# Transformer layer: causal attention beside a top-two routed mixture of experts

A Trainium2 kernel in Tile, and a series of changes to it. Each change is traced through the code, then its result is given.

The kernel normalizes eight blocks of 512 tokens, transposes them into `xnT`, and feeds both causal attention and a mixture of experts with one shared expert. Queries and keys are split into high and low parts, stored to DRAM and brought back by `fetch` into `qs` and `ks`; `look` finds row maxima `AHEAD` steps before `weigh` takes the exponentials, and `put_shift` writes the negated maxima into spare rows of `qs`. Expert work is a generator advanced by `extra()`, routing is another advanced by `some_routing()`, and smaller pieces are queued by step with `due` and run by `side` and `behind`. `manual_schedule` names PE, DVE, ACT and SP, and the framework derives its waits from the reads and writes that the code has issued so far, so a reader must come after its writer in the code. Tiles of one tag share a pool's slots, and `early.close()` returns the routing buffers before the later pools are opened.

## The inputs

The reference program's inputs, by name, type and shape:

~~~text
L0_attn_x: float32 [8, 512, 128]
L0_attn_W1: float32 [128, 384]
L0_attn_b1: float32 [384]
L0_attn_Wp: float32 [128, 128]
L0_attn_bp: float32 [128]
L0_ffn_gate_w: float32 [8, 128]
L0_ffn_expert_gate: float32 [8, 352, 128]
L0_ffn_expert_up: float32 [8, 352, 128]
L0_ffn_expert_down: float32 [8, 128, 352]
L0_ffn_shared_gate: float32 [352, 128]
L0_ffn_shared_up: float32 [352, 128]
L0_ffn_shared_down: float32 [128, 352]
~~~

## The kernel

This version passes the check below. Parts that the changes do not touch are left out, as marked.

~~~python
from contextlib import ExitStack, nullcontext
from functools import partial
import concourse.bass as bass
import concourse.tile as tile
from concourse import mybir
from concourse.bass import ds, ts
from concourse.masks import make_identity
from concourse._compat import with_exitstack
F32 = mybir.dt.float32
I32 = mybir.dt.int32
BF16 = mybir.dt.bfloat16
F32R = mybir.dt.float32r
AF = mybir.ActivationFunctionType
ALU = mybir.AluOpType
AX = mybir.AxisListType
PSUM = bass.MemoryType.PSUM
PE = mybir.EngineType.PE
SP = mybir.EngineType.SP
DVE = mybir.EngineType.DVE
ACT = mybir.EngineType.Activation
DRAM = bass.MemoryType.DRAM
SYNC = mybir.DependencyInfo(mybir.DependencyClass.Sync, mybir.DependencyReason.DATA)
P = 128
B, S, E = 8, 512, 128
H, D = 16, 8
NC = S // P
NT = B * NC
NG = H // 4
HH = H // 2
HP = HH // 2
NU = 3
NV = 2
AHEAD = 9
NE = 8
FF = 352
NF = 3
FP = NF * P
TOPK = 2
NP = TOPK * NT * P
BLK = P
MB = 2
FIRST = 13
LAST = (13, 14, 15)
PAIR = MB * BLK
NB = (NP // BLK + NE - 1 + MB - 1) // MB * MB
PURE = NP // PAIR
MIXED = NB - PURE * MB
ROW = E + TOPK
PIECE = 8
FILL = 2
BUSY = 22
PLACES = TOPK * NT * P
EPS = 1e-5
MASKED = -1e30
WHOLE = 1.5 * 2.0**23
LEAST = -3e38
QK = 4 * D
SIDE = 64
HALF = 16
# ... lines 60 to 75 left out
):
    nc = tc.nc
    const = ctx.enter_context(tc.tile_pool(name="const", bufs=1))
    ctx.enter_context(tc.manual_schedule(engines={PE, DVE, ACT, SP}))
    eps_sb = const.tile([P, 1], F32, name="eps_sb")
    nc.vector.memset(eps_sb, EPS)
    x_sb = const.tile([P, NT, E], F32, name="x_sb")
    w1q_sb = const.tile([E, P], F32, name="w1q_sb")
    w1k_sb = const.tile([E, P], F32, name="w1k_sb")
    bq_sb = const.tile([P, 1], F32, name="bq_sb")
    bk_sb = const.tile([P, 1], F32, name="bk_sb")
    w1v_sb = const.tile([E, H * D], F32, name="w1v_sb")
    bv_sb = const.tile([P, H, D], F32, name="bv_sb")
    gate_sb = const.tile([E, 32], F32, name="gate_sb")
    nc.vector.memset(gate_sb, 0.0)
    ws_sb = const.tile([P, 3 * FP], F32, name="ws_sb")
    wp_sb = const.tile([E, E], F32, name="wp_sb")
    bp_sb = const.tile([P, E], F32, name="bp_sb")
    def load_x(b):
        nc.sync.dma_start(x_sb[:, ts(b, NC), :], x[b].rearrange("(p c) e -> p c e", c=NC))
    root = const.tile([P, 1], F32, name="root")
    nc.scalar.activation(root, eps_sb, AF.Sqrt)
    load_x(0)
    nc.sync.dma_start(w1q_sb, w1q)
    nc.sync.dma_start(w1k_sb, w1k)
    nc.scalar.dma_start(gate_sb[:, :NE], gate_w)
    nc.scalar.dma_start(bq_sb, bq)
# ... lines 103 to 105 left out
    nc.scalar.dma_start(bv_sb.rearrange("p h d -> p (h d)"), bv.to_broadcast([P, H * D]))
    nc.sync.dma_start(ws_sb, w_exp[NE])
    for b in range(2, B):
        load_x(b)
    ident = const.tile([P, P], F32, name="ident")
    make_identity(nc, ident)
    v_ext = []
    for i in range(NV):
        t = const.tile([P, NC, H, 32], F32, name=f"v_ext{i}")
        v_ext.append(t)
    qs = const.tile([P, NU, HP, S], F32R, name="qs")
    ks = const.tile([P, NU, HP, S], F32R, name="ks")
    fills = const.tile([3, P], F32, name="fills")
    nc.vector.memset(fills, 1.0)
    nc.vector.memset(fills[:1], 0.0)
    def constant_rows(t, rows):
        for at_ in (QK, SIDE + QK):
            flat = t[at_ : at_ + rows].rearrange("p u i (c s) -> p (u i c) s", s=P)
            nc.sync.dma_start(
                flat.bitcast(F32),
                fills[:rows].unsqueeze(1).to_broadcast([rows, NU * HP * NC, P]),
            )
    mask_q = const.tile([P, P], BF16, name="mask_q")
# ... lines 129 to 133 left out
    eye_2 = const.tile([P, 2, P], BF16, name="eye_2")
    mask_q2 = const.tile([P, 2, P], BF16, name="mask_q2")
    mask_k2 = const.tile([P, 2, P], BF16, name="mask_k2")
# ... lines 137 to 146 left out
    for t in v_ext:
        nc.gpsimd.memset(t, 0.0)
        for u in range(2):
            nc.gpsimd.memset(t[:, :, ts(u, HH), u * HALF + D : u * HALF + D + 1], 1.0)
    ones16 = const.tile([P, P], BF16, name="ones16")
    nc.gpsimd.memset(ones16, 1.0)
    before = const.tile([P, P], BF16, name="before")
# ... lines 154 to 158 left out
    count_i = const.tile([P, NB], I32, name="count_i")
    nc.gpsimd.iota(count_i, pattern=[[1, NB]], base=0, channel_multiplier=0)
    upto = const.tile([P, NE, NE], F32, name="upto")
# ... lines 162 to 166 left out
    tops = const.tile([P, 2, 2, NC], F32, name="tops")
    nc.vector.memset(tops, LEAST)
    diag = const.tile([P, 2, 2, NC], F32, name="diag")
    xnT = const.tile([E, NT * P], F32, name="xnT")
    own_p = const.tile([P, 1], F32, name="own_p")
# ... lines 172 to 174 left out
    upto_p = const.tile([P, P], BF16, name="upto_p")
# ... lines 176 to 178 left out
    token = const.tile([P, NB], I32, name="token")
    goal = const.tile([P, NB], I32, name="goal")
    second = const.tile([P, 2, NB], F32, name="second")
    expert = const.tile([P, PURE + MIXED], I32, name="expert")
    dram1 = ctx.enter_context(tc.tile_pool(name="dram1", bufs=1, space=DRAM))
    table = dram1.tile([NT * P, ROW], F32, name="table")
    results = dram1.tile([PLACES, E], F32, name="results")
    def pool(name, bufs, **kw):
        return ctx.enter_context(tc.tile_pool(name=name, bufs=bufs, **kw))
    dram = pool("scratch", 2, space=DRAM)
    qk = pool("qk", 1)
    at = pool("at", 2)
    pr = pool("prob", 4)
    hid = pool("hid", 2)
# ... lines 193 to 197 left out
    def misc(shape, name, dtype=F32):
        return mi_ps.tile(shape, dtype, tag="mi", name=name)
    a_sb, in_dram, parts_of = {}, {}, {}
    def in_order(v):
        return v.rearrange("e (p c) -> e c p", c=NC)
    ordered = {}
    def put_in_order(b, tiles):
        o = at.tile([E, S], F32, name="ordered")
        nc.scalar.copy(in_order(o), tiles.rearrange("e (c p) -> e c p", p=P))
        ordered[b] = o
    def project_qk(b, i):
        if i == 0:
            p_new = qk.tile([P, 2, 2, S], F32R, name="parts")
            parts_of[b] = p_new
        parts = parts_of[b]
        w, bias = ((w1q_sb, bq_sb), (w1k_sb, bk_sb))[i]
        ps = misc([P, S], "qk_ps")
        nc.tensor.matmul(ps, lhsT=w, rhs=ordered[b], start=True, stop=True)
        nc.scalar.activation(parts[:, i, 0, :], ps, AF.Identity, bias=bias)
        nc.vector.scalar_tensor_tensor(
            parts[:, i, 1, :], ps, bias, parts[:, i, 0, :].bitcast(F32), ALU.add, ALU.subtract
        )
        return partial(store_qk, b, i)
    def store_qk(b, i):
        parts = parts_of[b]
        name = "qk"[i]
        for half in range(2):
            to = dram.tile([2, SIDE, S], F32, name=f"d{name}{half}")
            nc.sync.dma_start(
                to.rearrange("r p s -> p r s"), parts[ts(half, SIDE), i].bitcast(F32)
            )
            in_dram.setdefault((b, half), []).append(to.rearrange("r (d h) s -> r d h s", h=HH))
    def project_v(b):
        ps = misc([P, NC, H, D], "v_ps")
        for c in range(NC):
            nc.tensor.matmul(
                ps[:, c].rearrange("p h d -> p (h d)"),
                lhsT=ordered[b][:, ts(c, P)], rhs=w1v_sb, start=True, stop=True,
            )
        for u in range(2):
            nc.vector.tensor_tensor(
                v_ext[b % NV][:, :, ts(u, HH), ds(u * HALF, D)], ps[:, :, ts(u, HH)],
                bv_sb[:, ts(u, HH)].unsqueeze(1).to_broadcast([P, NC, HH, D]), ALU.add,
            )
    def fetch(u):
        from_q, from_k = in_dram[divmod(u, 2)]
        for t in range(2):
            for a in range(2):
                at_ = SIDE * t + 2 * D * a
                nc.sync.dma_start(
                    ks[at_ : at_ + 2 * D, u % NU].bitcast(F32),
                    from_k[:, :, t::2].rearrange("r d h s -> (r d) h s"),
                )
                if a == 0:
                    nc.sync.dma_start(
                        qs[at_ : at_ + 2 * D, u % NU].bitcast(F32),
                        from_q[:, :, t::2].rearrange("r d h s -> (r d) h s"),
                    )
                else:
                    for r in range(2):
                        d = nc.sync.dma_start(
                            qs[at_ + D * r : at_ + D * r + D, u % NU].bitcast(F32),
                            from_q[1 - r, :, t::2],
                        )
        return d.ins
    def rows_of(n, jj, rows):
        u, i, t = n // 2 % NU, n % 2 * 2 + jj // 2, jj % 2
        at_ = slice(SIDE * t, SIDE * t + rows)
        return qs[at_, u, i, :], ks[at_, u, i, :]
    def mask_half(out_, t, k, mask):
        nc.tensor.matmul(
            out_, lhsT=eye_2[ts(t, SIDE), k], rhs=mask, start=False, stop=True,
            skip_group_check=True,
        )
    TILES = [("wide", 0), ("wide", 2), ("mixed", 0), ("mixed", 2), ("half", 0)]
    NTILES = len(TILES)
    def fill(n, kind, j, bare, spare):
        ps = m_ps.tile([P, 2, S], F32, name="sc") if spare else w_ps.tile([P, 2, S], F32, name="scT")
        def part(out_, jj, width, first):
            q, k = rows_of(n, jj, QK + 3)
            i = NC - width // P
            nc.tensor.matmul(
                out_, lhsT=k[:, ts(i, P)], rhs=q[:, i * P :], start=first, stop=True,
                skip_group_check=True,
            )
        if kind == "half":
            blocks = [(u * 2 * P, 2 * P) for u in range(2)]
        else:
            blocks = [(0, S)] if kind == "wide" else [(0, 3 * P), (3 * P, P)]
        for at_, width in blocks:
            for t in range(2):
                jj = (at_ // P if kind == "half" else j) + t
                part(ps[:, t, at_ : at_ + width], jj, width, at_ == 0)
        if not bare:
# ... lines 292 to 296 left out
    MASKED_TILES = (0, 2)
    ahead = []
    def prepare(n, i):
        ps = m_ps.tile([P, 2, S], F32, name="sc")
        if i in MASKED_TILES:
            nc.scalar.copy(
                ps.rearrange("p t (b k) -> p (t b) k", k=P),
                mask_q.unsqueeze(1).to_broadcast([P, 2 * NC, P]),
            )
        ahead.append(ps)
    def peak_scores(n, i):
        ready_ = bool(ahead)
        ps = ahead.pop() if ready_ else m_ps.tile([P, 2, S], F32, name="sc")
        def part(at_, jj, c, key, count, start):
            q, k = rows_of(n, jj, QK + 1 if n else QK)
            nc.tensor.matmul(
                ps[:, jj % 2, ts(at_, P) if count == 1 else ds(at_ * P, count * P)],
                lhsT=q[:, ts(c, P)], rhs=k[:, key * P : (key + count) * P],
                start=start, stop=True, skip_group_check=True,
            )
# ... lines 317 to 319 left out
        elif i in MASKED_TILES:
            blocks = [(c, j, c, c, 1, not ready_ and c == 0) for c in range(NC)]
        else:
            blocks = [(0, j, 3, 0, 3, True), (3, j, 1, 0, 1, False)]
        for at_, jj, *rest in blocks:
# ... lines 325 to 334 left out
    def maxima(n, i):
# ... lines 336 to 341 left out
        elif i in MASKED_TILES:
            nc.vector.tensor_reduce(
                diag[:, :, i // 2, :], ps.rearrange("p t (b k) -> p t b k", k=P), AX.X, ALU.max
            )
        else:
            nc.vector.tensor_reduce(tops[:, :, i // 2, 3], ps[:, :, : 3 * P], AX.X, ALU.max)
            nc.vector.tensor_reduce(tops[:, :, i // 2, 1], ps[:, :, 3 * P :], AX.X, ALU.max)
    def shift_parts(n):
        top = at.tile([P, 2, 2 * NC], F32, name="row_max")
        nc.vector.tensor_tensor(
            top.rearrange("p t (i c) -> p t i c", c=NC), tops, diag, ALU.max
        )
        parts = at.tile([P, 2, 2, 2 * NC], F32R, name="m_parts")
        hi, lo = parts[:, :, 0], parts[:, :, 1]
        nc.vector.tensor_scalar_mul(hi, top, -1.0)
        nc.vector.scalar_tensor_tensor(lo, top, -1.0, hi.bitcast(F32), ALU.mult, ALU.subtract)
        return parts
    def shift(n, parts):
        ps = misc([32, P], "mT_ps")
        nc.tensor.transpose(
            ps, parts.rearrange("p t r m -> p (t r m)").bitcast(F32), ident
        )
        mT = at.tile([32, P], F32R, name="mT")
        nc.vector.tensor_copy(mT, ps)
        return partial(put_shift, n, mT)
    def put_shift(n, mT):
        for t in range(2):
            row = SIDE * t + QK + 1
            nc.sync.dma_start(
                qs[row : row + 2, n // 2 % NU, ts(n % 2, 2), :].rearrange(
                    "r i (c s) -> r (i c) s", s=P
                ).bitcast(F32),
                mT[ts(t, 16)].bitcast(F32),
            )
    masked = []
    def on_pool():
        return tc.issue_after(masked[-1]) if masked else nullcontext()
    def weigh(n, kind, j, by_pool, spare):
        ps = fill(n, kind, j, by_pool, spare)
        pT = pr.tile([P, 2, S], F32, name="pT")
        nc.scalar.activation(pT, ps, AF.Exp, scale=D**-0.5)
        if by_pool:
            if kind == "half":
                diagonals = [pT.rearrange("p t (u k) -> p (t u) k", u=2)[:, :, :P]]
            else:
                diagonals = [pT[:, :, :P]] + ([pT[:, :, 3 * P :]] if kind == "mixed" else [])
            for d in diagonals:
                m = nc.gpsimd.affine_select(
                    out=d, in_=d, pattern=[[0, d.shape[1]], [1, P]], compare_op=ALU.is_ge,
                    fill=0.0, base=0, channel_multiplier=-1,
                )
                masked.append(m.ins)
        return pT
    def attend(n, tiles, av):
        b, g = divmod(n, NG)
        def add(jj, c, weights):
            at_ = HH * (g % 2) + 4 * (g // 2) + jj
            nc.tensor.matmul(
                av[32 * jj : 32 * jj + 32, c * P :], lhsT=v_ext[b % NV][:, c, at_, :],
                rhs=weights, start=(c == 0 and g % 2 == 0), stop=(c == NC - 1 and g % 2 == 1),
                skip_group_check=True,
            )
        heads = [(j + t, pT[:, t]) for _, j, pT in reversed(tiles) for t in range(2)]
        kind = tiles[0][0]
        if kind == "wide":
            for jj, w in heads:
                add(jj, 0, w)
        elif kind == "mixed":
            for jj, w in heads:
                add(jj, 1, w[:, : 3 * P])
            for jj, w in heads:
                add(jj, 3, w[:, 3 * P :])
        else:
            for t, w in heads:
                for u in range(2):
                    add(2 * u + t, 2, w[:, ts(u, 2 * P)])
    group_sums = {}
    def evacuate(n, av):
        o_sb = at.tile([P, S], F32, name="o_sb")
        nc.scalar.copy(o_sb, av)
        group_sums[n] = o_sb
    def divide(n):
# ... lines 424 to 426 left out
        for c in range(NC):
            nc.tensor.transpose(ot[:, c].rearrange("p j s -> p (j s)"), o_sb[:, ts(c, P)], ident)
        rden = at.tile([P, NC, 4, 2, 1], F32, name="rden")
        sums = ot.rearrange("p c j (u s) -> p c j u s", u=2)
# ... lines 431 to 434 left out
        if g == 1:
            a_new = at.tile([P, NC, E], F32, name="a_new")
# ... lines 437 to 442 left out
    def turn(b):
        ps = misc([E, S], "aT_ps")
        for c in range(NC):
            nc.tensor.transpose(ps[:, ts(c, P)], a_sb[b][:, c, :], ident)
        nc.scalar.copy(xnT[:, ts(home(b), S)].rearrange("e (c p) -> e c p", p=P), in_order(ps))
    def home(b):
        return b % (LAST[0] * MB // NC)
    def offset(b):
        xb = x_sb[:, ts(b, NC), :]
        with on_pool():
            nc.gpsimd.tensor_tensor(xb, xb, bp_sb.unsqueeze(1).to_broadcast([P, NC, E]), ALU.add)
    def join(b):
        ps = misc([P, NC, E], "p_ps")
        for c in range(NC):
            nc.tensor.matmul(
                ps[:, c], lhsT=xnT[:, ts(home(b) * NC + c, P)], rhs=wp_sb, start=True, stop=True
            )
        xb = x_sb[:, ts(b, NC), :]
        nc.vector.tensor_tensor(xb, ps, xb, ALU.add)
# ... lines 462 to 467 left out
    def load_weights(k, c):
        if k >= len(stream) or stream[k][0] == "shared":
            return
        j = stream[k][1]
        if j < PURE and c:
            return
        j = j if j < PURE else PURE + MB * (j - PURE) + c
        e = nc.sync.value_load(expert[0:1, j : j + 1], min_val=0, max_val=NE - 1)
        w = later_pools["wexp"].tile([P, 3 * FP], F32, name="w")
        nc.sync.dma_start(w, w_exp[ds(e, 1)].rearrange("o p f -> p (o f)"))
        weights.setdefault(k, []).append(w)
    def load_slots(k):
# ... lines 480 to 482 left out
        s = later_pools["inp"].tile([P, MB, ROW], F32, name="s")
# ... lines 484 to 491 left out
    def turn_slots(k):
        kind, j = stream[k]
        if kind == "shared":
            turned[k] = [ws_sb], xnT[:, ts(j, PAIR)]
            return
        s = held[k]
        ps = misc([E, PAIR], "s_ps")
        for c in range(MB):
            nc.tensor.transpose(ps[:, ts(c, P)], s[:, c, :E], ident)
        sT = later_pools["turned"].tile([E, PAIR], F32, name="sT")
        nc.scalar.copy(sT, ps)
        turned[k] = weights[k], sT
    def choose_weights(k):
        kind, j = stream[k]
        if kind == "shared":
            return
        w_own = later_pools["scales"].tile([P, MB, 2], F32, name="w_own")
        wide = second[:, :, ts(j, MB)].rearrange("p i c -> p c i")
        nc.vector.tensor_tensor(w_own, held[k][:, :, E:], wide, ALU.mult)
        scales[k] = later_pools["scales"].tile([P, MB, 1], F32, name="scale")
        nc.vector.tensor_tensor(scales[k], w_own[:, :, :1], w_own[:, :, 1:], ALU.add)
    def chunk(k, f):
        w, sT = turned[k]
        if f == 0:
            h_new = hid.tile([P, NF, PAIR], F32, name="h")
# ... lines 517 to 526 left out
        th = res.tile([P, PAIR], F32, name="th")
        nc.scalar.activation(th, gu[:, 0], AF.Tanh, scale=0.5)
        nc.vector.scalar_tensor_tensor(th, th, 1.0, gu[:, 0], ALU.add, ALU.mult)
        nc.vector.tensor_tensor(h[:, f], gu[:, 1], th, ALU.mult)
    placed = []
    to_place = []
    def place_rows(at_, o):
        with on_pool():
            d = nc.gpsimd.indirect_dma_start(
                results, bass.IndirectOffsetOnAxis(ap=goal[:, at_ : at_ + 1], axis=0), o, None,
                bounds_check=PLACES - 1, oob_is_err=False,
            )
        if placed:
            tc.declare_no_dep(d.ins, group="places", reason="no two results share a place")
        tc.add_to_no_dep_group("places", d.ins)
        placed.append(d.ins)
    def down(k, c):
        kind, j = stream[k]
# ... lines 545 to 547 left out
        for f in range(NF):
            nc.tensor.matmul(
                y, lhsT=h[:, f, ts(c, P)], rhs=w[c % len(w)][:, ds(2 * FP + f * P, P)],
                start=(f == 0), stop=(f == NF - 1),
            )
        if kind == "routed":
            at_ = MB * j + c
            o = res.tile([P, E], F32, name="o")
            nc.scalar.activation(o, y, AF.Identity, scale=scales[k][:, c])
            to_place.append(partial(place_rows, at_, o))
        else:
            xb = x_sb[:, j * MB + c, :]
            nc.vector.scalar_tensor_tensor(xb, y, 0.5, xb, ALU.mult, ALU.add)
# ... lines 561 to 564 left out
    def experts():
        turn_slots(0)
        turn_slots(1)
        for k in range(len(stream)):
            load_slots(k + 3)
            yield partial(chunk, k, 0), [partial(down, k - 1, 0)] if k else []
            yield partial(chunk, k, 1), (
                [partial(down, k - 1, 1)] if k else []
            ) + [partial(choose_weights, k)]
            load_weights(k + 2, 0)
            yield partial(chunk, k, 2), [partial(turn_slots, k + 2)] if k + 2 < len(stream) else []
            load_weights(k + 2, 1)
        yield None, [partial(down, len(stream) - 1, c) for c in range(MB)]
    def gather(i, b):
        with on_pool():
            d = nc.gpsimd.dma_start(
                x_sb[:, ts(b, NC), :],
                results[ts(i * B + b, S)].rearrange("(p c) e -> p c e", c=NC),
                accum_op=ALU.add,
            )
        for o in placed:
            tc.add_manual_dep(d.ins, o.name, SYNC, reason="any block may hold these tokens")
# ... lines 587 to 595 left out
    def due(step, f, to=None):
        (ready if to is None else to).setdefault(step, []).append(f)
    def look(t):
        n, i = divmod(t, NTILES)
        maxima(n, i)
        if i == NTILES - 1:
            return lambda: due(t - AHEAD + 1, partial(shift, n, shift_parts(n)))
        return lambda: None
    def side(step, most):
        for f in ready.pop(step, []):
            then(step, f())
        for _ in range(most):
            if aside:
                aside.pop(0)()
    def behind(step):
        for f in behind_all.pop(step, []):
            then(step, f())
    def then(step, more):
        if more is not None:
            due(step + 1, more)
    through = []
    def extra():
        do, more = next(beside, (None, []))
        if do is None and not more:
            through.append(True)
        if do is not None:
            do()
        aside.extend(more)
    early = ExitStack()
    hot_pool = early.enter_context(tc.tile_pool(name="hot", bufs=3))
    ro = early.enter_context(tc.tile_pool(name="router", bufs=1))
    ln = early.enter_context(tc.tile_pool(name="ln", bufs=2))
    rows = ro.tile([P, NT, ROW], F32, name="rows")
    count = ro.tile([P, PURE + 2 * MIXED], F32, name="count")
    count16 = ro.tile([P, NB], BF16, name="count16")
# ... lines 631 to 634 left out
    logits = ro.tile([P, NT, NE], F32, name="logits")
    same_expert = ro.tile([P, NE, NT], BF16, name="same_expert")
    nc.gpsimd.memset(same_expert, 1.0)
    nc.gpsimd.memset(same_expert[:, :, :1], 0.0)
    same_tile = ro.tile([P, NT, NE], F32, name="same_tile")
    nc.gpsimd.memset(same_tile, 1.0)
    nc.gpsimd.memset(same_tile[:, :, :1], 0.0)
    full_at = ro.tile([P, NT * P // BLK], F32, name="full_at")
    nc.gpsimd.tensor_scalar_mul(full_at, count16[:, : NT * P // BLK], float(BLK))
    rstd = ro.tile([P, NT], F32, name="rstd")
    less = ro.tile([P, NT], F32, name="less")
    stats = ro.tile([P, NT, 6], F32, name="stats")
    var = ro.tile([P, NT], F32, name="var")
    mean = ro.tile([P, NT], F32, name="mean")
    def measure(t0, t1):
        for t in range(t0, t1):
            nc.vector.bn_stats(stats[:, t], x_sb[:, t, :])
    def scale(b0, b1):
        these = slice(b0 * NC, b1 * NC)
        n = (b1 - b0) * NC
        v, r, l, m = var[:, these], rstd[:, these], less[:, these], mean[:, these]
        st = stats[:, these]
        a = ln.tile([P, n], F32, name=f"a{n}")
        if b0 < 2:
            eng = nc.vector
            eng.tensor_tensor(a, st[:, :, 1], st[:, :, 4], ALU.subtract)
            eng.tensor_tensor(v, st[:, :, 2], st[:, :, 5], ALU.add)
            eng.scalar_tensor_tensor(a, a, 0.25, a, ALU.mult, ALU.mult)
            eng.scalar_tensor_tensor(v, v, 1.0 / E, a, ALU.mult, ALU.add)
            nc.scalar.activation(a, v, AF.Sqrt, bias=eps_sb)
            eng.tensor_tensor(m, st[:, :, 1], st[:, :, 4], ALU.add)
            eng.reciprocal(r, a)
            eng.scalar_tensor_tensor(l, m, -0.5, r, ALU.mult, ALU.mult)
            return
        eng = nc.gpsimd
        eng.tensor_tensor(a, st[:, :, 1], st[:, :, 4], ALU.subtract)
        eng.tensor_tensor(m, st[:, :, 1], st[:, :, 4], ALU.add)
        eng.tensor_tensor(v, st[:, :, 2], st[:, :, 5], ALU.add)
        eng.tensor_tensor(a, a, a, ALU.mult)
        eng.tensor_scalar(v, v, 1.0 / E, EPS, ALU.mult, ALU.add)
        eng.tensor_scalar_mul(a, a, 0.25)
        eng.tensor_tensor(v, v, a, ALU.add)
        eng.tensor_scalar(
            r.bitcast(I32), v.bitcast(I32), -0.5, float(0x5F3759DF), ALU.mult, ALU.add
        )
        for _ in range(3):
            eng.tensor_tensor(a, r, r, ALU.mult)
            eng.tensor_tensor(a, a, v, ALU.mult)
            eng.tensor_scalar(a, a, -0.5, 1.5, ALU.mult, ALU.add)
            eng.tensor_tensor(r, r, a, ALU.mult)
        eng.tensor_scalar_mul(m, m, -0.5)
        eng.tensor_tensor(l, m, r, ALU.mult)
    def norm(b):
        for c in range(NC):
            t = b * NC + c
            if c % 2:
                nc.scalar.activation(
                    rows[:, t, :E], x_sb[:, t, :], AF.Identity,
                    bias=less[:, t : t + 1], scale=rstd[:, t : t + 1],
                )
            elif b > 1:
                nc.gpsimd.tensor_scalar(
                    rows[:, t, :E], x_sb[:, t, :], rstd[:, t : t + 1], less[:, t : t + 1],
                    ALU.mult, ALU.add,
                )
            else:
                nc.vector.scalar_tensor_tensor(
                    rows[:, t, :E], x_sb[:, t, :], rstd[:, t : t + 1],
                    less[:, t : t + 1].to_broadcast([P, E]), ALU.mult, ALU.add,
                )
    def turn_rows(b):
        tp = misc([E, S], "tp")
        for c in range(NC):
            nc.tensor.transpose(tp[:, ts(c, P)], rows[:, b * NC + c, :E], ident)
        if b:
            nc.scalar.copy(xnT[:, ts(b, S)], tp)
        else:
            put_in_order(b, tp)
            nc.vector.tensor_copy(xnT[:, ts(b, S)], tp)
    def gates(b0):
        ps = misc([P, S], "lgT")
        for i in range(4):
            nc.tensor.matmul(
                ps[ts(i, 32)], lhsT=gate_sb, rhs=xnT[:, ts(b0 + i, S)], start=True, stop=True,
                skip_group_check=True,
            )
        lgT = at.tile([P, S], F32, tag="o_sb", name="lgT_sb")
        nc.scalar.copy(lgT, ps)
        return partial(turn_gates, b0, lgT)
    def turn_gates(b0, lgT):
        lg = misc([P, NC, 4, 32], "lg")
        for c in range(NC):
            nc.tensor.transpose(lg[:, c].rearrange("p i e -> p (i e)"), lgT[:, ts(c, P)], ident)
        nc.scalar.copy(
            logits[:, b0 * NC : (b0 + 4) * NC].rearrange("p (i c) e -> p c i e", c=NC),
            lg[:, :, :, :NE],
        )
    def spread(v):
        return v.unsqueeze(2).to_broadcast([P, NT, NE])
    def route():
        def flat(v):
            return v.rearrange("p a b -> p (a b)")
        lmax = ro.tile([P, NT], F32, name="lmax")
        nc.vector.tensor_reduce(lmax, logits, AX.X, ALU.max)
        prob = ro.tile([P, NT, NE], F32, name="prob")
        hots = ro.tile([P, TOPK, NT, NE], F32, name="hots")
        equal = ro.tile([P, NT, NE], F32, name="equal")
        nth = ro.tile([P, NT, NE], F32, name="nth")
        left, tops = logits, [lmax]
        for i in range(TOPK):
            if i:
                rest = ro.tile([P, NT, NE], F32, tag="rest", name="rest")
# ... lines 747 to 750 left out
                top = ro.tile([P, NT], F32, name=f"top{i}")
# ... lines 752 to 770 left out
        second_p = ro.tile([P, NT], F32, name="second_p")
        nc.vector.tensor_tensor(second_p, tops[1], lmax, ALU.subtract)
        both = ro.tile([P, NE, NT], BF16, name="both")
# ... lines 774 to 778 left out
        run = ro.tile([P, NE, NT], BF16, name="run")
# ... lines 780 to 782 left out
        place, total_ps = sums_ps[:, :NT], sums_ps[:, NT]
        nc.tensor.matmul(
            flat(place), lhsT=ones16, rhs=run.rearrange("p e t -> p t e"), start=True, stop=False
        )
        nc.tensor.matmul(
            flat(place), lhsT=before, rhs=both.rearrange("p e t -> p t e"), start=False, stop=True
        )
        nc.tensor.matmul(total_ps, lhsT=ones16, rhs=run[:, :, NT - 1], start=True, stop=True)
        psum = ro.tile([P, NT], F32, name="psum")
        nc.vector.tensor_reduce(psum, prob, AX.X, ALU.add)
        nc.vector.reciprocal(psum, psum)
        total = ro.tile([P, NE], F32, name="total")
        nc.vector.tensor_copy(total, total_ps)
        placed_in = ro.tile([P, NT, NE], F32, name="placed_in")
        nc.scalar.copy(placed_in, place)
        yield
        most = NT * P // BLK
        over = ro.tile([P, NE, most], F32, tag="rest", name="over")
# ... lines 801 to 804 left out
        own = ro.tile([P, 2, NE], F32, name="own")
        blocks = ro.tile([P, 2, NE], F32, name="blocks")
# ... lines 807 to 812 left out
        sums = ro.tile([P, 2, NE, NE], F32, name="sums")
# ... lines 814 to 818 left out
        ends = ro.tile([P, 2, NE], F32, name="ends")
        nc.vector.tensor_reduce(ends, sums, AX.X, ALU.add)
        alone_at = ro.tile([P, 1], F32, name="alone_at")
        nc.vector.tensor_scalar_max(alone_at, ends[:, 0, NE - 1 :], float(PURE * MB))
        nc.vector.tensor_scalar(ends[:, 1], ends[:, 1], alone_at, None, ALU.add)
        starts = ro.tile([P, 2, NE], F32, name="starts")
        nc.vector.tensor_tensor(starts, ends, own, ALU.subtract)
        apart = ro.tile([P, NE], F32, name="apart")
        paired = ro.tile([P, NE], F32, name="paired")
        where = ro.tile([P, NT, NE], F32, name="where")
        def every(v):
            return v.unsqueeze(1).to_broadcast([P, NT, NE])
# ... lines 831 to 845 left out
        own_sum = ro.tile([P, TOPK, NT], F32, name="own_sum")
        nc.vector.tensor_reduce(own_sum, hots, AX.X, ALU.add)
        slot = ro.tile([P, TOPK * NT], I32, name="slot")
        nc.vector.tensor_copy(slot, flat(own_sum))
        yield
        pos_i = ro.tile([P, TOPK * NT], I32, name="pos_i")
        blk_i = ro.tile([P, TOPK * NT], I32, name="blk_i")
        nc.vector.tensor_scalar(pos_i, slot, BLK - 1, None, ALU.bitwise_and)
        nc.vector.tensor_scalar(blk_i, slot, 7, None, ALU.logical_shift_right)
        pos = ro.tile([P, TOPK * NT], F32, name="pos")
        blk = ro.tile([P, TOPK * NT], BF16, name="blk")
# ... lines 857 to 860 left out
        wsum = ro.tile([P, NT], F32, name="wsum")
        nc.vector.scalar_tensor_tensor(wsum, psum, 1e-20, second_p, ALU.add, ALU.add)
        nc.vector.reciprocal(wsum, wsum)
        for i, p_ in enumerate((psum, second_p)):
            nc.vector.scalar_tensor_tensor(
                rows[:, :, E + i], p_, 0.5, wsum, ALU.mult, ALU.mult
            )
        to_table = table.rearrange("(b p c) e -> p b c e", p=P, c=NC)
        found = ro.tile([P, 2, NB], F32, name="found")
# ... lines 870 to 872 left out
        def compare(m):
            these = ts(m, PIECE)
            def over(v):
                return v[:, these].unsqueeze(2).to_broadcast([P, PIECE, NB])
            what = hot_pool.tile([P, 2, PIECE, NB], BF16, name="what")
# ... lines 878 to 881 left out
            there = hot_pool.tile([P, PIECE, P], BF16, name="there")
# ... lines 883 to 889 left out
        def own(m):
            nc.scalar.activation(whats[m][:, 1], whats[m][:, 0], AF.Identity, scale=own_p)
        def gather_up(m):
            sums_of = misc([P, 2, NB], "sums_of")
            for t in range(PIECE):
                nc.tensor.matmul(
                    sums_of, lhsT=theres[m][:, t], rhs=whats[m][:, :, t], start=(t == 0),
                    stop=(t == PIECE - 1),
                )
            nc.vector.tensor_tensor(found, found, sums_of, ALU.add)
        listed = PURE + 2 * MIXED
        done = ro.tile([P, listed, NE], F32, name="done")
        def compare_ends():
            for i, these in enumerate((slice(0, listed - MIXED), slice(listed - MIXED, listed))):
                shape = [P, these.stop - these.start, NE]
                nc.vector.tensor_tensor(
                    done[:, these], count[:, these].unsqueeze(2).to_broadcast(shape),
                    ends[:, i].unsqueeze(1).to_broadcast(shape), ALU.is_ge,
                )
        def count_ends():
            which = ro.tile([P, listed], F32, name="which")
            nc.vector.tensor_reduce(which, done, AX.X, ALU.add)
            last = which[:, PURE : PURE + MIXED]
            nc.vector.tensor_tensor(last, last, which[:, PURE + MIXED :], ALU.add)
            past = ro.tile([P, MIXED], F32, name="past")
            nc.vector.tensor_scalar(
                past, count[:, PURE + MIXED :], alone_at, -float(NE), ALU.is_ge, ALU.mult
            )
            nc.vector.tensor_tensor(last, last, past, ALU.add)
            nc.vector.tensor_scalar_min(expert, which[:, : PURE + MIXED], float(NE - 1))
        experts_of = (compare_ends, count_ends)
        for m in range(pieces + 2):
# ... lines 922 to 925 left out
            if m < pieces:
                if m % 2 == 0:
                    two = PIECE // NC
                    nc.sync.dma_start(
                        to_table[:, ts(m // 2, two)],
                        rows[:, ts(m // 2, PIECE)].rearrange("p (b c) e -> p b c e", c=NC),
                    )
                compare(m)
            else:
                experts_of[m - pieces]()
            yield
        turn_, part = found[:, 0], found[:, 1]
        inverse = ro.tile([P, NB], F32, name="inverse")
# ... lines 939 to 942 left out
        number = ro.tile([P, NB], F32, name="number")
        chunk_i = ro.tile([P, NB], I32, name="chunk_i")
        nc.vector.tensor_scalar_add(chunk_i, turn_, float(NC - 1))
        nc.vector.tensor_scalar(chunk_i, chunk_i, NC - 1, None, ALU.bitwise_and)
        chunk_of = ro.tile([P, NB], F32, name="chunk_of")
# ... lines 948 to 951 left out
        absent = ro.tile([P, NB], F32, name="absent")
# ... lines 953 to 958 left out
        )
        nc.vector.tensor_scalar(token, number, -float(P), 0.0, ALU.add, ALU.max)
    routing = route()
    done_routing = []
    def some_routing():
        if not done_routing and next(routing, "end") == "end":
            done_routing.append(True)
            early.close()
            later_pools["wexp"] = pool("wexp", 3 * MB)
            later_pools["inp"] = pool("inp", 6)
            later_pools["turned"] = pool("turned", 3)
            later_pools["scales"] = pool("scales", 4)
    measure(0, NC)
    scale(0, 1)
    norm(0)
    turn_rows(0)
    then_q = project_qk(0, 0)
    then_k = project_qk(0, 1)
    then_q()
    then_k()
    fetch(0)
    constant_rows(ks, 3)
    constant_rows(qs, 1)
    measure(NC, 2 * NC)
    scale(1, 2)
    norm(1)
    measure(2 * NC, 4 * NC)
    scale(2, 4)
    project_v(0)
    extra()
    turn_rows(1)
    extra()
    side(-99, 2)
    measure(4 * NC, B * NC)
    scale(4, B)
    norm(2)
    norm(3)
    for b in range(2, 2 + FILL):
        extra()
        side(-99, 2)
        turn_rows(b)
    fetch(1)
    nc.sync.dma_start(wp_sb, wp)
    nc.sync.dma_start(bp_sb, bp.to_broadcast([P, E]))
    due(-AHEAD, partial(gates, 0))
    for at_, b in ((-AHEAD, 4), (2 - AHEAD, 6)):
        due(at_, partial(norm, b))
        due(at_ + 1, partial(turn_rows, b))
        due(at_ + 1, partial(norm, b + 1))
        due(at_ + 2, partial(turn_rows, b + 1))
    due(5 - AHEAD, partial(gates, 4))
    for b in range(1, B):
        at_ = 5 * NG * (b - 1)
        first = {1: 1, 2: 19}.get(b, at_ - 5)
        due(first - 1, partial(put_in_order, b, xnT[:, ts(b, S)]), behind_all)
        due(first, partial(project_qk, b, 0), behind_all)
        due(first + (1 if b < 3 else 2), partial(project_qk, b, 1), behind_all)
        due(at_ + (8 if b > 1 else 3), partial(project_v, b), behind_all)
    routed = -2
    alone = set(range(3, 21, 2))
    for t in range(AHEAD):
        parts_then = look(t)
        extra()
        parts_then()
        if t - AHEAD >= routed:
            some_routing()
        side(t - AHEAD, 2)
        behind(t - AHEAD)
    for n in range(B * NG):
        b, g = divmod(n, NG)
        waiting = []
        for i, (kind, j) in enumerate(TILES):
            step = n * NTILES + i
            if i == 1 and n % 2 == 1 and (n + 3) // 2 < 2 * B:
                fetch((n + 3) // 2)
            by_pool = step >= BUSY and len(placed) < NB
            spare = step >= total_steps - AHEAD + 1 and step % 2 == 1
            waiting.append((kind, j, weigh(n, kind, j, by_pool, spare)))
            while to_place:
                to_place.pop(0)()
            parts_then = look(step + AHEAD) if step + AHEAD < total_steps else lambda: None
            if step not in alone:
                extra()
            parts_then()
            if done_routing and step + AHEAD + 1 < total_steps:
                prepare(*divmod(step + AHEAD + 1, NTILES))
            if step >= routed:
                some_routing()
            side(step, 2)
            for f in late:
                f()
            behind(step)
            late = []
            if i == 1 and g % 2 == 0:
                av = av_ps.tile([P, S], F32, name="av")
# ... lines 1054 to 1070 left out
    for f in late:
        f()
    for step in sorted(set(ready) | set(behind_all)):
        for f in ready.pop(step, []) + behind_all.pop(step, []):
            more = f()
            if more is not None:
                more()
    for b in range(B):
        nc.sync.dma_start(out[b].rearrange("(p c) e -> p c e", c=NC), x_sb[:, ts(b, NC), :])
_OUT = (B, S, E)
def _lay_out(inp):
# ... lines 1082 to 1085 left out
    def by_dim(v):
        halves = v.reshape(*v.shape[:-2], 2, HH, D)
        return np.swapaxes(halves, -1, -2).reshape(*v.shape[:-2], D * H)
    def experts(name):
        return np.concatenate([a[f"L0_ffn_expert_{name}"], a[f"L0_ffn_shared_{name}"][None]], axis=0)
    def by_parity(v):
        return v.reshape(-1, NG // 2, 2, 4 * D).swapaxes(1, 2).reshape(-1, H * D)
# ... lines 1093 to 1111 left out
def kernel(**inputs):
# ... lines 1113 to 1116 left out
    args = [
        nc.dram_tensor(k, v.shape, mybir.dt.from_np(v.dtype), kind="ExternalInput").ap()
        for k, v in arrays.items()
    ]
    args.append(nc.dram_tensor("out_0_dram", _OUT, F32, kind="ExternalOutput").ap())
# ... lines 1122 to 1126 left out
~~~

## The check

Each version is built for the chip and then run in the instruction-level simulator with its race detector on. The run must end, and the outputs must be finite and agree with the reference within bounds. A version can fail by a data race (a PSUM bank conflict among them), a semaphore race, a deadlock, NaN or inf, wrong values, a read of memory that it has not written, or a refusal by the build. The simulator fills memory that was never written with NaN and refuses most reads of bytes that still belong to an earlier tile. Tile gives a tile its slot at its first write; tiles of one tag take their slots in the order in which the code first writes them, while other ready work may be reordered; a deadlock over slots is found when the kernel is built.

## Change 1, to the kernel above

~~~diff
--- before.py
+++ after.py
@@ -239,9 +239,10 @@
                 v_ext[b % NV][:, :, ts(u, HH), ds(u * HALF, D)], ps[:, :, ts(u, HH)],
                 bv_sb[:, ts(u, HH)].unsqueeze(1).to_broadcast([P, NC, HH, D]), ALU.add,
             )
-    def fetch(u):
+    def fetch(u, i0=0, i1=HP):
         from_q, from_k = in_dram[divmod(u, 2)]
         for t in range(2):
+            heads = slice(t + 2 * i0, min(t + 2 * i1, HH), 2)
             for a in range(2):
                 at_ = SIDE * t + 2 * D * a
                 nc.sync.dma_start(
@@ -250,16 +251,15 @@
                 )
                 if a == 0:
                     nc.sync.dma_start(
-                        qs[at_ : at_ + 2 * D, u % NU].bitcast(F32),
-                        from_q[:, :, t::2].rearrange("r d h s -> (r d) h s"),
+                        qs[at_ : at_ + 2 * D, u % NU, i0:i1].bitcast(F32),
+                        from_q[:, :, heads].rearrange("r d h s -> (r d) h s"),
                     )
                 else:
                     for r in range(2):
-                        d = nc.sync.dma_start(
-                            qs[at_ + D * r : at_ + D * r + D, u % NU].bitcast(F32),
-                            from_q[1 - r, :, t::2],
+                        nc.sync.dma_start(
+                            qs[at_ + D * r : at_ + D * r + D, u % NU, i0:i1].bitcast(F32),
+                            from_q[1 - r, :, heads],
                         )
-        return d.ins
     def rows_of(n, jj, rows):
         u, i, t = n // 2 % NU, n % 2 * 2 + jj // 2, jj % 2
         at_ = slice(SIDE * t, SIDE * t + rows)
@@ -704,13 +704,18 @@
                 )
     def turn_rows(b):
         tp = misc([E, S], "tp")
+        if b:
+            for c in range(NC):
+                nc.tensor.transpose(tp[:, ts(c, P)], rows[:, b * NC + c, :E], ident)
+            nc.scalar.copy(xnT[:, ts(b, S)], tp)
+            return
+        turned_ = in_order(tp)
         for c in range(NC):
-            nc.tensor.transpose(tp[:, ts(c, P)], rows[:, b * NC + c, :E], ident)
-        if b:
-            nc.scalar.copy(xnT[:, ts(b, S)], tp)
-        else:
-            put_in_order(b, tp)
-            nc.vector.tensor_copy(xnT[:, ts(b, S)], tp)
+            nc.tensor.transpose(turned_[:, c], rows[:, c, :E], ident)
+        o = at.tile([E, S], F32, name="ordered")
+        nc.scalar.copy(o, tp)
+        ordered[b] = o
+        nc.vector.tensor_copy(xnT[:, :S].rearrange("e (c p) -> e c p", p=P), turned_)
     def gates(b0):
         ps = misc([P, S], "lgT")
         for i in range(4):
@@ -971,27 +976,28 @@
     measure(0, NC)
     scale(0, 1)
     norm(0)
+    measure(NC, 2 * NC)
     turn_rows(0)
+    scale(1, 2)
+    norm(1)
     then_q = project_qk(0, 0)
     then_k = project_qk(0, 1)
     then_q()
     then_k()
-    fetch(0)
+    fetch(0, 0, HP // 2)
+    fetch(0, HP // 2, HP)
     constant_rows(ks, 3)
     constant_rows(qs, 1)
-    measure(NC, 2 * NC)
-    scale(1, 2)
-    norm(1)
     measure(2 * NC, 4 * NC)
     scale(2, 4)
+    turn_rows(1)
     project_v(0)
-    extra()
-    turn_rows(1)
-    extra()
-    side(-99, 2)
+    for _ in range(5):
+        extra()
+        side(-99, 2)
+    norm(2)
     measure(4 * NC, B * NC)
     scale(4, B)
-    norm(2)
     norm(3)
     for b in range(2, 2 + FILL):
         extra()
@@ -1015,7 +1021,7 @@
         due(first + (1 if b < 3 else 2), partial(project_qk, b, 1), behind_all)
         due(at_ + (8 if b > 1 else 3), partial(project_v, b), behind_all)
     routed = -2
-    alone = set(range(3, 21, 2))
+    alone = set(range(3, 21, 2)) | {12, 16, 20}
     for t in range(AHEAD):
         parts_then = look(t)
         extra()
~~~

The change lets `fetch` copy a range of heads into `qs`, transposes the first block straight into token order in PSUM, and reorders the opening calls, with more `extra()` early and more steps in `alone`. Two things are to be checked: whether the two `fetch(0, ...)` calls together fill every head of `qs` and `ks` correctly, and whether `ordered[0]` and `xnT` keep their token orders through `turned_`.

`fetch(0, 0, HP // 2)` has `i0 = 0` and `i1 = 2`, so `heads` is 0, 2 for `t = 0` and 1, 3 for `t = 1`. `fetch(0, HP // 2, HP)` gives 4, 6 and, through `min(9, 8)`, 5, 7. They land in indices 0:2 and 2:4 of `qs`, so head `t + 2 * i` sits at index `i`, where `rows_of` looks. The `ks` copy takes `t::2` in both calls; the second repeats the same bytes.

`rows[p, c]` holds token 4p + c. `turned_[:, c]` is columns 4p + c of `tp`, so `tp` and its copy `o` are in token order. `xnT` column 128c + p takes `turned_[:, c, p]`, the transpose of `rows[p, c]`. The Trainium skill's PSUM page says that a clear touches bits, not data, so four transposes into disjoint columns of one bank survive.

`norm(1)` precedes `turn_rows(1)` in the code. The seventh `extra()`, which opens pair 2 and so block 1 of `xnT`, follows both. Sixteen calls now precede step 0 instead of 13, and 12 of steps 0 to 20 are in `alone` instead of nine, so step 20 still ends with 25 calls and the routed pairs open at the same steps as before.

Verdict: it passes the check.

Result: the version passed the check.

## Change 2, to the kernel above

~~~diff
--- before.py
+++ after.py
@@ -239,9 +239,10 @@
                 v_ext[b % NV][:, :, ts(u, HH), ds(u * HALF, D)], ps[:, :, ts(u, HH)],
                 bv_sb[:, ts(u, HH)].unsqueeze(1).to_broadcast([P, NC, HH, D]), ALU.add,
             )
-    def fetch(u):
+    def fetch(u, i0=0, i1=HP):
         from_q, from_k = in_dram[divmod(u, 2)]
         for t in range(2):
+            heads = slice(t + 2 * i0, min(t + 2 * i1, HH), 2)
             for a in range(2):
                 at_ = SIDE * t + 2 * D * a
                 nc.sync.dma_start(
@@ -250,16 +251,15 @@
                 )
                 if a == 0:
                     nc.sync.dma_start(
-                        qs[at_ : at_ + 2 * D, u % NU].bitcast(F32),
-                        from_q[:, :, t::2].rearrange("r d h s -> (r d) h s"),
+                        qs[at_ : at_ + 2 * D, u % NU, i0:i1].bitcast(F32),
+                        from_q[:, :, heads].rearrange("r d h s -> (r d) h s"),
                     )
                 else:
                     for r in range(2):
-                        d = nc.sync.dma_start(
-                            qs[at_ + D * r : at_ + D * r + D, u % NU].bitcast(F32),
-                            from_q[1 - r, :, t::2],
+                        nc.sync.dma_start(
+                            qs[at_ + D * r : at_ + D * r + D, u % NU, i0:i1].bitcast(F32),
+                            from_q[1 - r, :, heads],
                         )
-        return d.ins
     def rows_of(n, jj, rows):
         u, i, t = n // 2 % NU, n % 2 * 2 + jj // 2, jj % 2
         at_ = slice(SIDE * t, SIDE * t + rows)
@@ -971,7 +971,10 @@
     measure(0, NC)
     scale(0, 1)
     norm(0)
+    measure(NC, 2 * NC)
     turn_rows(0)
+    scale(1, 2)
+    norm(1)
     then_q = project_qk(0, 0)
     then_k = project_qk(0, 1)
     then_q()
@@ -1014,7 +1017,7 @@
         due(first, partial(project_qk, b, 0), behind_all)
         due(first + (1 if b < 3 else 2), partial(project_qk, b, 1), behind_all)
         due(at_ + (8 if b > 1 else 3), partial(project_v, b), behind_all)
-    routed = -2
+    routed = 0
     alone = set(range(3, 21, 2))
     for t in range(AHEAD):
         parts_then = look(t)
~~~

The change gives `fetch` an optional head range for `qs`, adds an earlier `measure`, `scale` and `norm` of block 1 beside the existing ones, and sets `routed` to 0. Two things are to be checked: whether `route()` finishes and `later_pools` is filled before `experts()` reaches its first routed block, and whether both passes over block 1 leave the same values in `rows` for `turn_rows(1)`.

The opening makes 4 `extra()` calls and the loop over `AHEAD` makes 9, so 13 precede step 0. Steps 0 to 20 add 12, since nine are in `alone`, and the 31st call falls at step 26. Each pair takes three calls, so that one opens k = 10 and calls `load_slots(k + 3)`, that is `load_slots(13)`, for the first routed pair with `FIRST = 13`. `some_routing()` has by then run 26 times, at steps 0 to 25. The yields of `route()`, those in the lines left out included, are 14 plus `pieces + 2` = 10, for 64 columns in pieces of 8; the 25th call ends them and fills `later_pools`.

`scale(1, 2)` starts `a`, `v` and `m` from `stats`, which `measure` takes from `x_sb`, and `norm(1)` overwrites `rows[:, 4:8, :E]`. Nothing is accumulated from one pass to the next. No `extra()` lies before the second pass, so no `down` has altered `x_sb`, and both passes write equal values before `turn_rows(1)`.

Every `fetch` call here uses the defaults, for which `heads` equals `t::2` and `i0:i1` is 0:4.

Verdict: it passes the check.

Result: the version passed the check.

## Change 3, to the kernel above

~~~diff
--- before.py
+++ after.py
@@ -30,7 +30,7 @@
 HP = HH // 2
 NU = 3
 NV = 2
-AHEAD = 9
+AHEAD = 7
 NE = 8
 FF = 352
 NF = 3
~~~

The change lowers `AHEAD` from 9 to 7, which shortens the lead of `look` over `weigh` and moves every call scheduled relative to `-AHEAD`. Two things are to be checked: whether `put_shift` still writes its rows of `qs` before `fill` reads them, and whether `turn_gates` has written all of `logits` before `route()`, started at `routed`, reads them.

`look(t)` finishes group n at t = 5n + 4, which is step 5n - 3 when `AHEAD` is 7. `shift` is then due at 5n - 2, and `then` puts `put_shift` at 5n - 1. `weigh` first calls `fill` for group n at step 5n. `side` of step 5n - 1 comes earlier in the code, for n = 0 at t = 6, so the shift rows of `qs` are written before they are read.

`gates(0)` is due at -7, so `turn_gates(0, ...)` at -6 fills tiles 0 to 15 of `logits`. `gates(4)` is due at `5 - AHEAD` = -2 and returns `turn_gates`, which lands at -1. `routed` is -2. At t = 5 the loop calls `some_routing()` before `side(t - AHEAD, 2)`, so `route()` issues `nc.vector.tensor_reduce(lmax, logits, AX.X, ALU.max)` over all 32 tiles while even `gates(4)` has not been issued.

No wait can be derived for a write that comes later in the code. The reduction reads tiles 16 to 31 of `logits`, which nothing has written.

Verdict: it reads memory that it has not written, or goes out of bounds.

Result: the version read memory that it had not written, or went out of bounds.

~~~text
RuntimeError: Attempt to read data for sbuf tensor logits_212 (id: 45) accessed memory that's partially uninitialized
~~~

## Change 4, on top of change 1

~~~diff
--- before.py
+++ after.py
@@ -256,10 +256,11 @@
                     )
                 else:
                     for r in range(2):
-                        nc.sync.dma_start(
-                            qs[at_ + D * r : at_ + D * r + D, u % NU, i0:i1].bitcast(F32),
-                            from_q[1 - r, :, heads],
+                        d = nc.sync.dma_start(
+                            qs[at_ + D * r : at_ + D * r + D, u % NU].bitcast(F32),
+                            from_q[1 - r, :, t::2],
                         )
+        return d.ins
     def rows_of(n, jj, rows):
         u, i, t = n // 2 % NU, n % 2 * 2 + jj // 2, jj % 2
         at_ = slice(SIDE * t, SIDE * t + rows)
~~~

The change makes the swapped copy into `qs` cover all heads on every `fetch` call again, and returns the last DMA's instruction, while the first `qs` copy keeps its head range. Two things are to be checked: whether the swapped rows written by both `fetch(0, ...)` calls hold the same data in order, and whether the ranged `qs` copies still cover every head before `rows_of` readers use them.

The swapped copy writes `qs[at_ + D * r : at_ + D * r + D, u % NU]`, all four indices, from `from_q[1 - r, :, t::2]`, the four heads of parity `t`. Both `fetch(0, ...)` calls take `from_q` from `in_dram[(0, 0)]`, which is stored once, so both write equal bytes to the same rows. The Trainium skill's DMA page says that a shared queue does not order two DMAs, but the framework tracks a write after a write, and equal bytes leave nothing for their order to change. The source is 8 by 4 by 512, which matches the 8 rows, 4 indices and 512 columns of the destination.

The plain copy uses `i0:i1`. The first call moves heads 0, 2 or 1, 3 into indices 0:2, and the second moves 4, 6 or 5, 7 into 2:4. All four are present for both values of `t`, and every default call covers 0:4 at once. The first reader through `rows_of` is in `look(0)`, which the code reaches after both calls. No printed caller uses the returned `d.ins`.

Verdict: it passes the check.

Result: the version passed the check.

## Change 5, on top of change 1

~~~diff
--- before.py
+++ after.py
@@ -246,13 +246,13 @@
             for a in range(2):
                 at_ = SIDE * t + 2 * D * a
                 nc.sync.dma_start(
-                    ks[at_ : at_ + 2 * D, u % NU].bitcast(F32),
-                    from_k[:, :, t::2].rearrange("r d h s -> (r d) h s"),
+                    ks[at_ : at_ + 2 * D, u % NU, i0:i1].bitcast(F32),
+                    from_k[:, :, heads].rearrange("r d h s -> (r d) h s"),
                 )
                 if a == 0:
                     nc.sync.dma_start(
-                        qs[at_ : at_ + 2 * D, u % NU, i0:i1].bitcast(F32),
-                        from_q[:, :, heads].rearrange("r d h s -> (r d) h s"),
+                        qs[at_ : at_ + 2 * D, u % NU].bitcast(F32),
+                        from_q[:, :, t::2].rearrange("r d h s -> (r d) h s"),
                     )
                 else:
                     for r in range(2):
~~~

The change limits the `ks` copy in `fetch` to the requested head range and makes the unswapped `qs` copy cover all heads on every call. Two things are to be checked: whether `heads` selects exactly the heads that belong in `ks[..., i0:i1]` for both values of `t`, and whether the unswapped `qs` rows, written by both `fetch(0, ...)` calls, end with the right data.

`heads` is `slice(t + 2 * i0, min(t + 2 * i1, HH), 2)`. For `i0:i1` = 0:2 it yields 0, 2 when `t = 0` and 1, 3 when `t = 1`; for 2:4 it yields 4, 6 and 5, 7, the last bounded by `min(9, 8)`. Each selection has two heads for two indices of `ks`, and head `t + 2 * i` lands at index `i`. `rows_of` takes `i` as `n % 2 * 2 + jj // 2` and `t` as `jj % 2`, the same mapping. Both values of `a` use the slice, so rows 0 to 31 of each side are complete after the second call.

The plain `qs` copy moves `from_q[:, :, t::2]` into all four indices on each call. Its source in `in_dram[(0, 0)]` is stored once, by `then_q()`, so the second call writes the bytes of the first. The swapped rows still take 0:2 and then 2:4. The two calls stand before `look(0)`, the first reader, whose waits cover every writer issued ahead of it. Later calls use the defaults, 0:4, in all three copies.

Verdict: it passes the check.

Result: the version passed the check.

## Change 6, on top of change 1

~~~diff
--- before.py
+++ after.py
@@ -246,8 +246,8 @@
             for a in range(2):
                 at_ = SIDE * t + 2 * D * a
                 nc.sync.dma_start(
-                    ks[at_ : at_ + 2 * D, u % NU].bitcast(F32),
-                    from_k[:, :, t::2].rearrange("r d h s -> (r d) h s"),
+                    ks[at_ : at_ + 2 * D, u % NU, i0:i1].bitcast(F32),
+                    from_k[:, :, heads].rearrange("r d h s -> (r d) h s"),
                 )
                 if a == 0:
                     nc.sync.dma_start(
@@ -976,10 +976,7 @@
     measure(0, NC)
     scale(0, 1)
     norm(0)
-    measure(NC, 2 * NC)
     turn_rows(0)
-    scale(1, 2)
-    norm(1)
     then_q = project_qk(0, 0)
     then_k = project_qk(0, 1)
     then_q()
~~~

The change limits the `ks` copy in `fetch` to the requested head range, and removes the `measure(NC, 2 * NC)`, `scale(1, 2)` and `norm(1)` calls around `turn_rows(0)`. Two things are to be checked: whether the two `fetch(0, ...)` calls together fill every head of `ks`, and whether the block 1 part of `rows` is written before `turn_rows(1)` reads it.

The `ks` copy takes `heads` into `i0:i1`. `fetch(0, 0, HP // 2)` moves heads 0, 2 and 1, 3 into indices 0:2, and `fetch(0, HP // 2, HP)` moves 4, 6 and 5, 7 into 2:4. Both values of `a` do so, hence every head of `ks` is filled before `look(0)`.

In the version it starts from, `measure(NC, 2 * NC)`, `scale(1, 2)` and `norm(1)` stand only around `turn_rows(0)`. The remaining calls are `norm(0)`, `norm(2)`, `norm(3)` and the queued norms of blocks 4 to 7. The only other printed write to `rows` is in `route()`, and it fills the columns from `E` on. So `rows[:, 4:8, :E]` has no writer at all.

`turn_rows(1)` takes the branch `if b:` and transposes `rows[:, b * NC + c, :E]`, tiles 4 to 7, into the four quarters of `tp`. That memory was never written, so the simulator supplies NaN, and a transpose moves it unchanged into every element of `tp`.

Verdict: it produces NaN or inf.

Result: the version produced NaN or inf.

~~~text
NonfiniteError: tp_323 has 65536 nan elements, 100%
~~~
